# A change to a kernel

A Trainium2 kernel in raw Bass. Each change is traced through the code before it is run; then its result is given, and at the end why.

## The inputs

From the reference program:

~~~python
kernel_name = 'mk_vit_tower_d1_tok_img768_r4_7cfedf'
~~~

The reference program's inputs, by name, type and shape:

~~~text
x: float32 [64, 12, 224, 224]
L0_tok_channel_weights: float32 [12, 192]
L0_attn_w_qkv: float32 [192, 576]
L0_attn_w_proj: float32 [192, 192]
L0_attn_b_proj: float32 [192]
L0_ffn_router_w: float32 [8, 192]
L0_ffn_w1: float32 [8, 192, 768]
L0_ffn_b1: float32 [8, 768]
L0_ffn_w2: float32 [8, 768, 192]
L0_ffn_b2: float32 [8, 192]
~~~

## The kernel

This version passes the check below. Parts that the changes do not touch are left out, as marked.

~~~python
from contextlib import ExitStack
import numpy as np
import concourse.bass as bass
from concourse import mybir
ALU = mybir.AluOpType
ACT = mybir.ActivationFunctionType
F32 = mybir.dt.float32
F32R = mybir.dt.float32r
BF16 = mybir.dt.bfloat16
I32 = mybir.dt.int32
U32 = mybir.dt.uint32
AX = mybir.AxisListType
B, C, IMG, PATCH = 64, 12, 224, 16
G = IMG // PATCH
NTOK = G * G
E = 192
HEADS, HD = 12, 16
NE, FF = 8, 768
EPS = 1e-5
IPS = 4
# ... lines 21 to 27 stand in the diff
HV = HD + 1
NV = HEADS * HV
ATT = E + U
KA = (ATT + 1) // 2
KB = ATT - KA
RES = E + NE
ROW = E + NE + 1
T = 512
TP = T // 128
MC = FF // 128
KH = E // 2
KB1 = E - 128
# ... lines 40 to 48 stand in the diff
TAIL = (TILES - (STEPS - PRO) * TILES_PER_STEP) // TILES_PER_STEP
for _s in range(PRO, STEPS):
    assert 2 * NTOK * IPS * _s - T * (TILES_PER_STEP * (_s - PRO + 1) + 1) > NE * (T - 1)
assert 2 * NTOK * IPS * PRO - T > NE * (T - 1)
# ... lines 53 to 59 stand in the diff
    _C[_n] = (_W, _w)
    _W += _w
CONSTS = _W
def constants():
    c = np.zeros((128, CONSTS), np.float32)
    def put(name, a, rows):
# ... lines 66 to 72 stand in the diff
    put("block", np.kron(np.eye(IPS), np.ones((C, C))), w)
    first = np.zeros((U, NF))
    second = np.zeros((U, NF))
    once = np.ones(NF)
    for i in range(U):
        for k in range(i, U):
            f = FOFF[i] + k - i
            first[i, f] = second[k, f] = 1
            if i == k:
                once[f] = 0.5
    put("self", np.concatenate([first * once, second], 1), U)
    put("selg", np.concatenate([first * once, second, second * once, first], 1), U)
    e00 = np.zeros((U, U))
    e00[0, 0] = 1
    put("e00", e00, U)
    half = np.zeros((NF, NF))
    half[0, 0] = 0.5
    put("half", half, NF)
    wv = np.zeros((U, HEADS, HV))
    wv[0, :, HD] = 1
    put("wvinit", wv, U)
    put("iota", np.tile(np.arange(NE), (128, 1)), 128)
    put("base", np.tile(np.arange(NE) * CAP, (128, 1)), 128)
    t = np.arange(NT)
    put("ids", (t % IPS) * NTOK + (t // IPS) * TOK + np.arange(TOK)[:, None], TOK)
# ... lines 98 to 114 stand in the diff
    b2_d = nc.dram_tensor("b2_d", [NE, 3, E], BF16, kind="Internal").ap()
    with ExitStack() as ctx:
        def sb(name, shape, dt=F32):
            return ctx.enter_context(nc.sbuf_tensor(name, shape, dt))
        def sem(name):
            return ctx.enter_context(nc.semaphore(name))
        ps = ctx.enter_context(nc.psum_tensor("ps", [128, 8, 512], F32))
        cst = sb("cst", [128, CONSTS])
        tri = sb("tri", [TOK, 128], BF16)
        ones = sb("ones", [TOK, 128], BF16)
        mix = cst[0:IPS * C, _C["mixinit"][0]:_C["mixinit"][0] + 2 * IPS * C]
        gram = sb("gram", [C, C + IPS * C])
        cws = sb("cws", [C, E])
        cwc = sb("cwc", [C, E])
        cwT = sb("cwT", [KH, 2, U])
        rts = sb("rts", [NE, E])
        rtT = sb("rtT", [KH, 2, NE])
        small = sb("small", [C, 4])
# ... lines 133 to 135 left out
        resT = sb("resT", [KH, 4, KA])
        qk = sb("qk", [HD, 2, HEADS, U])
        amat = sb("amat", [U, HEADS, U])
        afac = sb("afac", [NF, 2, 2, NF])
        atmp = sb("atmp", [NF, 2, NF])
        score = sb("score", [NF, HEADS, NF])
        b2f = sb("b2f", [NE, 2, E])
# ... lines 143 to 151 stand in the diff
        newton = sb("newton", [TOK, 2, NT])
        phi = sb("phi", [TOK, NT, NF])
        gts = sb("gts", [U, IPS, NF])
        phiT = sb("phiT", [NF, NT * TOK])
        gws = sb("gws", [NF, IPS, NV])
        us = sb("us", [NF, HEADS, IPS, HV])
        rden = sb("rden", [TOK, 2, HEADS])
# ... lines 159 to 201 left out
        xh = sb("xh", [128, 3, T], F32R)
        xl = sb("xl", [128, 3, T], F32R)
        xb = sb("xb", [128, 3, T], F32R)
        hf = sb("hf", [128, 2, T])
        hh = sb("hh", [128, 3, T], F32R)
        hl = sb("hl", [128, 3, T], F32R)
        gmul = sb("gmul", [128, TP, NE])
        gate = sb("gate", [128, 3, TP])
        ys = sb("ys", [128, 3, TP, E])
        bmat = ys[0:U].rearrange("p a n e -> p (a n e)")[:, 0:HEADS * 2 * NF].rearrange("p (h f) -> p h f", h=HEADS)
        wqkv = w1r[0:KH].rearrange("p a f -> p (a f)")[:, 0:2 * 3 * E].rearrange("p (a f) -> p a f", a=2)
        def const(name, rows=128):
            o, w = _C[name]
            return cst[0:rows, o:o + w]
        d_cst, d_w, d_b2, d_pad = sem("d_cst"), sem("d_w"), sem("d_b2"), sem("d_pad")
        d_x = [sem(f"d_x{i}") for i in range(XSLOTS)]
        d_h1, d_scat, d_add = sem("d_h1"), sem("d_scat"), sem("d_add")
        d_rows = [sem(f"d_rows{i}") for i in range(3)]
# ... lines 220 to 229 stand in the diff
        def given(engine, name, ins):
            ins.then_inc(s_set[engine], 1)
        def set_wait(eng, engine, name):
            eng.wait_ge(s_set[engine], SETUP[engine].index(name) + 1)
        s_dve = sem("dve_step")
        s_dvs = sem("dve_setup")
# ... lines 236 to 243 stand in the diff
        s_gts, s_phTs = sem("moments_copied"), sem("phiT_copied")
        s_gw, s_gws = sem("gw_ready"), sem("gw_copied")
        s_u, s_us = sem("u_ready"), sem("u_copied")
        s_num, s_att = sem("num_ready"), sem("att_ready")
        s_turn, s_tA, s_tB = sem("att_turned"), sem("attT_by_act"), sem("attT_by_dve")
        s_res, s_h1 = sem("residual_ready"), sem("residual_copied")
        s_stored = sem("residual_stored")
        s_gap, s_th, s_norm = sem("gap_ready"), sem("tanh_ready"), sem("rows_normalised")
        s_mask, s_rank = sem("mask_ready"), sem("rank_ready")
        s_slots = sem("slots_ready")
        s_listed = sem("rows_listed")
        s_pick = sem("tile_picked")
        s_free = sem("tile_buffers_free")
        s_xt, s_xa, s_xd = sem("rows_turned"), sem("xT_by_act"), sem("xT_by_dve")
        s_w1h, s_w1l = sem("w1_high_ready"), sem("w1_low_ready")
        s_w2h, s_w2l = sem("w2_high_ready"), sem("w2_low_ready")
        s_h, s_hT, s_hl = sem("hidden_ready"), sem("hidden_gelu"), sem("hidden_low_ready")
        s_n, s_y, s_ys = sem("chunk_added"), sem("y_ready"), sem("y_scaled")
        s_gate = sem("gate_ready")
        s_avail = sem("lists_counted")
        s_waits = sem("waits_passed")
        s_ends = sem("list_ends_ready")
        NUMB, TURN, RESB = (1, 2, 0, 1), (2, 0, 1, 2), (0, 1, 2, 0)
        HB, XB = (3, 4, 5, 3, 5, 4), (4, 3)
        def yout(n):
            return ps[:, 6 + n // 2, (n % 2) * E:(n % 2 + 1) * E]
        def factors(h):
            return ps[0:NF, h % 6, 0:4 * NF].rearrange("p (a b f) -> p b a f", a=2, b=2)
# ... lines 272 to 278 stand in the diff
            for b, names in enumerate(ORDER if with_tiles else [STEP_ALONE]):
                for name in names:
                    before = name[0] == "<"
                    if name[before] in "LJZKMWXNYAF":
                        if with_tiles and name[before] in handlers:
                            handlers[name[before]](j + b - before, b - before,
                                                   *([int(name[before + 1:])] if name[before + 1:] else []))
                    elif name[0] == "P":
                        if with_step and pooling and "P" in handlers:
                            handlers["P"](s, part)
                        part += 1
                    elif with_step:
                        stage, quarter = (name.split(".") + [""])[0:2] if name[0] != "Q" else ("Q", name[1:])
                        if stage in handlers:
                            handlers[stage](s, *([int(quarter)] if quarter else []))
        def schedule(eng, handlers, prime=None, before_tail=None):
            with eng.Fori(0, PRO) as s:
                tiles_do(eng, handlers, s=s, with_tiles=False)
            if prime:
                prime()
            with eng.Fori(PRO, STEPS - 1) as s:
                tiles_do(eng, handlers, s=s, j=(s - PRO) * TILES_PER_STEP)
            s = STEPS - 1
            tiles_do(eng, handlers, s=s, j=(s - PRO) * TILES_PER_STEP, pooling=False)
            if before_tail:
                before_tail()
            with eng.Fori(0, TAIL) as i:
                tiles_do(eng, handlers, j=i * TILES_PER_STEP + (STEPS - PRO) * TILES_PER_STEP, with_step=False)
        def wait_first(eng, signal, value):
            eng.wait_ge(signal, value)
            eng.sem_inc(s_waits, 1)
        block = ctx.enter_context(nc.Block())
        @block.sync
        def _(sp):
# ... lines 313 to 320 stand in the diff
                (resB[E - KA:E - KA + C, 0:E], cw),
                (resB[E - KA + C:KB, 0:E], b_proj.rearrange("(a e) -> a e", a=1)),
                (b2f[:, 0, :], b2), (padi[:], padids),
            ]
            for dst, src in weights:
                sp.dma_start(dst, src).then_inc(d_w, 16)
# ... lines 327 to 333 stand in the diff
            sp.dma_start(out[TOKENS:TOKENS + T].rearrange("(p n) c -> p n c", n=TP),
                         pad[:, :, 0:E]).then_inc(d_pad, 16)
            set_wait(sp, "dve", "b2")
            sp.dma_start(b2_d, b2s[:]).then_inc(d_b2, 16)
# ... lines 338 to 345 stand in the diff
                wait_first(sp, s_pick, j + 1)
                e = sp.value_load(seli[0:1, buf, 0:1], min_val=0, max_val=NE - 1)
                row = sp.value_load(seli[0:1, buf, 1:2], min_val=0, max_val=IDLE)
                sp.wait_ge(s_free, j + 1)
                sp.wait_ge(s_listed, listed)
                w = d_rows[buf]
                sp.dma_start(xr[:, buf], rows_d[bass.ds(row, T)]
                             .rearrange("(p n) c -> p n c", n=TP)).then_inc(w, 16)
                sp.dma_start(b1s[:, buf], b1[bass.ds(e, 1)]
                             .rearrange("b p m -> p (b m)")).then_inc(w, 16)
                sp.dma_start(b2t[:, buf], b2_d[bass.ds(e, 1)]
                             .rearrange("b k c -> k (b c)")).then_inc(w, 16)
            def load_w1(j, buf, first=False):
                e = sp.value_load(seli[0:1, buf, 0:1], min_val=0, max_val=NE - 1)
                if not first:
                    sp.wait_ge(s_w1l, 2 * j)
                for dst, src in ((w1r[:, 0], w1[bass.ds(e, 1), 0:128]), (w1r[0:KB1, 1], w1[bass.ds(e, 1), 128:E]),
                                 (w1r[KB1:128, 1], w1[bass.ds(e, 1), 128:E])):
                    sp.dma_start(dst, src.rearrange("b p f -> p (b f)")).then_inc(d_w1, 16)
            def load_w2(j, buf, first=False):
                e = sp.value_load(seli[0:1, buf, 0:1], min_val=0, max_val=NE - 1)
                if not first:
                    sp.wait_ge(s_w2l, 2 * j)
                sp.dma_start(w2r[:], w2[bass.ds(e, 1)].rearrange("b (m p) f -> p (b m) f", p=128)).then_inc(d_w2, 16)
            listed = [None]
            steps_left = [True]
            def L(j, b):
                load_rows(j + 2, (b + 2) % 3, listed[0])
            def J(j, b):
                load_w1(j + 2, (b + 2) % 3)
            def K(j, b):
                load_w2(j + 1, (b + 1) % 3)
            def S10(s):
                sp.wait_ge(s_h1, s * IPS + IPS)
                for hf in range(2):
                    sp.dma_start(outv[bass.ds(s * IPS, IPS), :, hf].rearrange("b p e -> p b e"),
                                 h1s[:, hf * IPS:(hf + 1) * IPS, 0:E]).then_inc(d_h1, 16)
            handlers = {"P": P, "L": L, "J": J, "K": K, "S10": S10}
# ... lines 384 to 386 left out
            load_w1(0, 0, first=True)
            load_w2(0, 0, first=True)
# ... lines 389 to 393 left out
            steps_left[0] = False
# ... lines 395 to 398 left out
            for e in range(NE):
                end = sp.value_load(endi[0:1, e:e + 1], min_val=e * CAP,
                                    max_val=e * CAP + TOKENS)
                sp.dma_start(rows_d[bass.ds(end, T)].rearrange("(p n) c -> p n c", n=TP), pad[:]).then_inc(d_pad, 16)
# ... lines 403 to 411 left out
        @block.gpsimd
        def _(pool):
# ... lines 414 to 416 left out
            given("pool", "zeros", nc.gpsimd.memset(pad[:], 0.0))
# ... lines 418 to 421 left out
            nc.gpsimd.memset(cwT[:, :, 0:1], 0.0)
            given("pool", "fills", nc.gpsimd.memset(rstd1[:], 1.0))
            pool.wait_ge(d_w, 16 * 9)
            set_wait(pool, "pool", "zeros")
            given("pool", "pad", nc.gpsimd.tensor_copy(pad[:, :, ROW - 1:ROW].bitcast(I32), padi[:].unsqueeze(2)))
            def Q(s, q):
# ... lines 428 to 430 left out
                for t in (2 * q, 2 * q + 1):
                    for k in range(2):
                        pool.indirect_dma_start(
                            rows_d, bass.IndirectOffsetOnAxis(ap=sloti[:, k * NT + t:k * NT + t + 1], axis=0),
# ... lines 435 to 440 left out
            def A(j, b):
                wait_first(pool, s_ys, j * TP + 2 * TP)
                for n in range(TP):
                    pool.indirect_dma_start(
                        out, bass.IndirectOffsetOnAxis(ap=xr[:, b, n, ROW - 1:ROW].bitcast(I32), axis=0),
                        ys[:, b, n, :], None, compute_op=ALU.add).then_inc(d_add, 16)
            def F(j, b):
                pool.wait_ge(d_add, j * (16 * TP) + 2 * 16 * TP)
                pool.sem_inc(s_free, 1)
            def W(j, b, q):
# ... lines 451 to 454 left out
            def Z(j, b, q):
# ... lines 456 to 458 left out
            def prime():
                wait_first(pool, d_pad, 32)
                for n in range(TP):
                    pool.indirect_dma_start(
                        out, bass.IndirectOffsetOnAxis(ap=padi[:, n:n + 1], axis=0),
                        pad[:, n, 0:E], None, compute_op=ALU.add).then_inc(d_add, 16)
                W(-1, -1, 0)
                W(-1, -1, 1)
                Z(-1, -1, 0)
            schedule(pool, {"Q": Q, "A": A, "F": F, "W": W, "Z": Z}, prime=prime)
            F(TILES - 1, TILES - 1)
        @block.scalar
        def _(act):
            copy = nc.scalar.copy
            act.sem_inc(s_ys, TP)
            act.sem_inc(s_hT, 1)
            set_wait(act, "pe", "turned")
            turned = ps[0:KH, 1, 0:4 * KA].rearrange("p (a k) -> p a k", a=4)
            copy(resT[:, 0:2, :], turned[:, 0:2, :])
            given("act", "resT", copy(resT[:, 2:4, 0:KB], turned[:, 2:4, 0:KB]))
            set_wait(act, "pe", "logits")
            copy(resA[:, E:RES], ps[0:KA, 3, 0:NE])
            given("act", "logits", copy(resB[:, E:RES], ps[0:KB, 3, NE:2 * NE]))
            set_wait(act, "pe", "values")
            given("act", "values", copy(wv3[:, :, 0:HD], ps[0:U, 4, 0:E].rearrange("p (h d) -> p h d", h=HEADS)))
            set_wait(act, "pe", "qk")
            given("act", "qk", copy(qk[:].rearrange("p a h u -> p (a h u)"), ps[0:HD, 5, 0:2 * HEADS * U]))
            set_wait(act, "pe", "bmat")
            given("act", "bmat", copy(bmat.rearrange("p (a b) f -> p a (b f)", b=2), ps[0:U, 0:6, 0:4 * NF]))
            for h in range(HEADS):
                set_wait(act, "pe", f"factors{h}")
# ... lines 490 to 499 stand in the diff
                act.wait_ge(s_phT, s + 1)
                copy(phiT[:].rearrange("p (a b) -> p a b", a=2), ps[0:NF, 1:3, 0:IPS * TOK]).then_inc(s_phTs, 1)
            def S4(s):
                act.wait_ge(s_gw, s + 1)
                copy(gws[:].rearrange("p (a b) v -> p a (b v)", a=2), ps[0:NF, 0:2, 0:2 * NV]).then_inc(s_gws, 1)
            def S5(s):
                act.wait_ge(s_u, s + 1)
                hh = HEADS // 2
                w = hh * IPS * HV
                copy(us[:, 0:hh].rearrange("p h i v -> p (h i v)"), ps[0:NF, 2, 0:w])
                copy(us[:, hh:HEADS].rearrange("p h i v -> p (h i v)"), ps[0:NF, 0, 0:w]).then_inc(s_us, 1)
            def S7(s, g):
                act.wait_ge(s_turn, s * 4 + 2 * g + 1)
                copy(attA[:, g * IPS * TOK:(g + 1) * IPS * TOK],
                     ps[0:KA, TURN[2 * g], 0:IPS * TOK]).then_inc(s_tA, 1)
            def S8(s, q):
# ... lines 516 to 518 left out
                copy(h1s[:, 2 * q:2 * q + 2, :],
# ... lines 520 to 529 left out
            def M(j, b, m):
# ... lines 531 to 533 left out
                for dst in (hh[:, m % 3, :], hf[:, m % 2, :]):
                    last = nc.scalar.activation(dst, ps[:, HB[m], :], ACT.Gelu, bias=b1s[:, b, m:m + 1])
                last.then_inc(s_hT, 1)
            def W(j, b, q, first=False):
                cols = slice(q * FF // 2, (q + 1) * FF // 2)
                if not first:
# ... lines 540 to 542 left out
                copy(w1h[:, :, cols], w1r[:, :, cols]).then_inc(s_w1h, 1)
            def Z(j, b, q, first=False):
# ... lines 545 to 547 left out
                if not first:
                    act.wait_ge(s_n, nj * MC + 3 * q)
                copy(w2h[:, 3 * q:3 * q + 3], w2r[:, 3 * q:3 * q + 3]).then_inc(s_w2h, 1)
            def X(j, b, q):
                nb = (b + 1) % 3
                act.wait_ge(s_xt, j * 2 + q + 3)
                if q == 0:
                    copy(xh[:, nb], ps[:, XB[0], :]).then_inc(s_xa, 1)
                else:
                    copy(xb[KB1:128, nb], ps[KB1:128, XB[1], :]).then_inc(s_xa, 1)
            def Y(j, b):
# ... lines 559 to 561 left out
                        act.wait_ge(s_y, j + 1)
                    elif i == 2:
                        act.wait_ge(s_n, j * MC + MC + 3)
                    nc.scalar.activation(ys[:, b, i, :], yout(i), ACT.Copy,
                                         scale=gate[:, b, i:i + 1]).then_inc(s_ys, 1)
            def prime():
                W(-1, -1, 0, first=True)
                W(-1, -1, 1, first=True)
# ... lines 570 to 576 stand in the diff
            mm = nc.tensor.matmul
            ident = const("ident")
            pe.sem_inc(s_n, 3)
            def turn(dst, src):
                n = src.shape[0]
                return nc.tensor.transpose(dst, src, ident[0:n, 0:n])
            set_wait(pe, "dve", "router")
            for hf in range(2):
                cols = slice(hf * KH, (hf + 1) * KH)
                turn(ps[0:KH, 0, hf * C:(hf + 1) * C], cwc[:, cols])
                turn(ps[0:KH, 0, 64 + hf * NE:64 + (hf + 1) * NE], rts[:, cols])
                turn(ps[0:KH, 1, hf * KA:hf * KA + KA], resA[:, cols])
                last = turn(ps[0:KH, 1, (2 + hf) * KA:(2 + hf) * KA + KB], resB[:, cols])
            given("pe", "turned", last)
            set_wait(pe, "pool", "fills")
            set_wait(pe, "dve", "cwT")
            for hf in range(2):
                last = mm(ps[0:C, 2, 0:C], cwT[:, hf, 1:U], cwT[:, hf, 1:U], start=hf == 0, stop=hf == 1)
            given("pe", "gram", last)
            set_wait(pe, "dve", "gram")
            given("pe", "wide", mm(ps[0:C, 2, 64:64 + IPS * C], gram[:, 0:C], const("spread", C),
                                   start=True, stop=True))
# ... lines 599 to 604 stand in the diff
                for hf in range(2):
                    last = mm(ps[0:k, 3, r * NE:(r + 1) * NE], resT[:, 2 * r + hf, 0:k], rtT[:, hf, :],
                              start=hf == 0, stop=hf == 1)
            given("pe", "logits", last)
            for hf in range(2):
                last = mm(ps[0:U, 4, 0:E], cwT[:, hf, :], wqkv[:, hf, 2 * E:3 * E], start=hf == 0, stop=hf == 1)
            given("pe", "values", last)
            for a in range(2):
                for h in range(HEADS):
                    o = (a * HEADS + h) * U
                    for hf in range(2):
                        last = mm(ps[0:HD, 5, o:o + U], wqkv[:, hf, a * E + h * HD:a * E + (h + 1) * HD],
                                  cwT[:, hf, :], start=hf == 0, stop=hf == 1)
            given("pe", "qk", last)
            set_wait(pe, "act", "qk")
            for h in range(HEADS):
                last = mm(ps[0:U, 6, h * U:(h + 1) * U], qk[:, 0, h, :], qk[:, 1, h, :], start=True, stop=True)
            given("pe", "amat", last)
            set_wait(pe, "dve", "amat")
            for h in range(HEADS):
                last = mm(ps[0:U, h // 2, (h % 2) * 2 * NF:(h % 2 + 1) * 2 * NF], amat[:, h, :],
                          const("self", U), start=True, stop=True)
            given("pe", "bmat", last)
            set_wait(pe, "act", "bmat")
            selg = const("selg", U)
            for h in range(HEADS):
                if h >= 6:
                    set_wait(pe, "dve", f"score{h - 6}")
                for k in range(4):
                    last = mm(ps[0:NF, h % 6, k * NF:(k + 1) * NF], selg[:, k * NF:(k + 1) * NF],
                              bmat[:, h, (k % 2) * NF:(k % 2 + 1) * NF], start=True, stop=True)
# ... lines 636 to 653 stand in the diff
                for i in range(IPS):
                    for hf in range(2):
                        t = hf * IPS + i
                        last = mm(ps[0:U, 0, i * NF:(i + 1) * NF], phi[:, t, 0:U], phi[:, t, :],
                                  start=hf == 0, stop=hf == 1)
                last.then_inc(s_g, 1)
                for t in range(NT):
                    last = turn(ps[0:NF, 1 + t // IPS, (t % IPS) * TOK:(t % IPS + 1) * TOK], phi[:, t, :])
                last.then_inc(s_phT, 1)
            def S4(s):
                pe.wait_ge(s_gts, s + 1)
                pe.wait_ge(s_phTs, s + 1)
                for i in range(IPS):
                    last = mm(ps[0:NF, i // 2, (i % 2) * NV:(i % 2 + 1) * NV], gts[:, i, :],
                              const("wvinit", U), start=True, stop=True)
                last.then_inc(s_gw, 1)
            def S5(s):
                pe.wait_ge(s_gws, s + 1)
                for h in range(HEADS):
                    w = IPS * HV
                    bank, o = (2, h) if h < HEADS // 2 else (0, h - HEADS // 2)
                    last = mm(ps[0:NF, bank, o * w:(o + 1) * w].rearrange("p (i v) -> p i v", i=IPS),
                              score[:, h, :], gws[:, :, h * HV:(h + 1) * HV], start=True, stop=True)
                last.then_inc(s_u, 1)
            def S6(s, q):
# ... lines 679 to 682 left out
                for t in (2 * q, 2 * q + 1):
                    last = mm(ps[0:TOK, NUMB[q], (t % 2) * NV:(t % 2 + 1) * NV],
# ... lines 685 to 687 left out
            def S7(s, g):
# ... lines 689 to 696 left out
            def S8(s, q):
# ... lines 698 to 701 left out
                for t in (2 * q, 2 * q + 1):
                    o = ps[0:TOK, RESB[q], (t % 2) * RES:(t % 2 + 1) * RES]
                    mm(o, attA[:, t * TOK:(t + 1) * TOK], resA[:], start=True, stop=False)
                    last = mm(o, attB[:, t * TOK:(t + 1) * TOK], resB[:], start=False, stop=True)
                last.then_inc(s_res, 1)
            def S9(s):
                pe.wait_ge(s_mask, s + 1)
                w = (NT + 1) * NE
                mm(ps[:, 2, 0:w], tri[:], mask[:], start=True, stop=False)
                for k in range(1, NT + 1):
                    last = mm(ps[:, 2, k * NE:w], ones[:], mask[:, 0:w - k * NE], start=False, stop=k == NT)
                last.then_inc(s_rank, 1)
            def M(j, b, m):
# ... lines 715 to 727 left out
                for i, (w, r) in enumerate(parts):
                    last = mm(ps[:, HB[m], :], w, r, start=i == 0, stop=i == len(parts) - 1)
                last.then_inc(s_h, 1)
            def X(j, b, q, first=False):
# ... lines 732 to 734 left out
                if not first:
# ... lines 736 to 739 left out
            def N(j, b, m):
                if m % 3 == 0:
                    pe.wait_ge(s_w2l, j * 2 + 1 + m // 3)
                for n in range(TP):
                    cols = slice(n * 128, (n + 1) * 128)
                    if m == 0 and n % 2 == 0:
                        pe.wait_ge(s_ys, j * TP + n + 2)
                        mm(ps[:, 6 + n // 2, 0:2 * E].rearrange("p (a e) -> p a e", a=2), ones[0:3, :],
                           b2t[:, b, :].unsqueeze(1).to_broadcast([3, 2, E]), start=True, stop=False)
                    if n == 0:
                        pe.wait_ge(s_hl, j * MC + m + 3)
                    mm(yout(n), hh[:, m % 3, cols], w2h[:, m, :], start=False, stop=False)
                    mm(yout(n), hh[:, m % 3, cols], w2l[:, m, :], start=False, stop=False)
                    last = mm(yout(n), hl[:, m % 3, cols], w2h[:, m, :], start=False,
                              stop=m == MC - 1 and n % 2 == 1)
                    if m == MC - 1 and n == 1:
                        last.then_inc(s_y, 1)
                last.then_inc(s_n, 1)
# ... lines 758 to 764 stand in the diff
            V = nc.vector
            links = {"step": 45, "pick": 9, "gate": 1}
            own_sem = {"step": s_dve, "pick": s_dvp, "gate": s_dvg}
            pos_ = {k: 0 for k in links}
            def mark(ins, kind="step"):
                pos_[kind] += 1
                return ins.then_inc(own_sem[kind], 1)
            def own(i, kind="step", alone=False):
                wait = wait_first if alone else type(dve).wait_ge
                wait(dve, own_sem[kind], i * links[kind] + pos_[kind])
# ... lines 775 to 788 stand in the diff
                n_set[0] += 1
                ins.then_inc(s_dvs, 1)
                dve.wait_ge(s_dvs, n_set[0])
            dve.wait_ge(d_cst, 16)
            V.tensor_copy(base[:], const("base"))
            V.tensor_copy(cons[:], const("base"))
            V.tensor_copy(ids[:], const("ids", TOK))
            given("dve", "copies", V.tensor_copy(tri[:], const("tri", TOK)))
            dve.wait_ge(d_w, 16 * 9)
            link(V.tensor_reduce(small[:, 0:1], cws[:], AX.X, ALU.add))
            link(V.tensor_scalar(small[:, 1:2], small[:, 0:1], -1.0 / E, None, ALU.mult))
            given("dve", "cwc", V.tensor_scalar(cwc[:], cws[:], small[:, 1:2], None, ALU.add))
            link(V.tensor_reduce(smallr[:, 0:1], rts[:], AX.X, ALU.add))
            link(V.tensor_scalar(smallr[:, 1:2], smallr[:, 0:1], -1.0 / E, None, ALU.mult))
            given("dve", "router", V.tensor_scalar(rts[:], rts[:], smallr[:, 1:2], None, ALU.add))
            set_wait(dve, "pe", "turned")
            given("dve", "cwT", V.tensor_copy(cwT[:, :, 1:U], ps[0:KH, 0, 0:2 * C].rearrange("p (a c) -> p a c", a=2)))
            given("dve", "rtT", V.tensor_copy(rtT[:], ps[0:KH, 0, 64:64 + 2 * NE].rearrange("p (a c) -> p a c", a=2)))
            set_wait(dve, "pe", "gram")
            given("dve", "gram", V.tensor_scalar(gram[:, 0:C], ps[0:C, 2, 0:C], 1.0 / E, None, ALU.mult))
            set_wait(dve, "pe", "wide")
            given("dve", "wide", V.tensor_copy(gram[:, C:C + IPS * C], ps[0:C, 2, 64:64 + IPS * C]))
# ... lines 811 to 816 stand in the diff
                in1=const("e00", U).unsqueeze(1).to_broadcast([U, HEADS, U]), op0=ALU.mult, op1=ALU.add))
            set_wait(dve, "pool", "fills")
            for h in range(HEADS):
                for p in range(PARTS * h // HEADS, PARTS * (h + 1) // HEADS):
                    P(-1, p, first=True)
                set_wait(dve, "act", f"factors{h}")
                if h:
                    set_wait(dve, "dve", f"score{h - 1}")
                link(V.tensor_tensor(atmp[:], factors(h)[:, 0], afac[:, h % 2], ALU.mult))
                given("dve", f"score{h}", V.tensor_tensor(score[:, h, :], atmp[:, 0], atmp[:, 1], ALU.add))
            set_wait(dve, "dve", f"score{HEADS - 1}")
            given("dve", "score", V.tensor_scalar(score[0:1, :, 0:1], score[0:1, :, 0:1], 0.5, None, ALU.add))
# ... lines 829 to 832 left out
            given("dve", "b2", V.tensor_copy(b2s[:, 2], b2f[:, 0]))
            def inverse_root(s, y, v):
                mark(V.tensor_scalar(y.bitcast(I32), v.bitcast(I32), -0.5, float(0x5f3759df), ALU.mult, ALU.add))
                own(s)
                for _ in range(3):
                    mark(V.tensor_tensor(newton[:, 0], y, y, ALU.mult))
                    own(s)
                    mark(V.scalar_tensor_tensor(out=newton[:, 1], in0=newton[:, 0], scalar=-0.5, in1=v,
                                                op0=ALU.mult, op1=ALU.mult))
                    own(s)
                    mark(V.scalar_tensor_tensor(out=y, in0=newton[:, 1], scalar=1.5, in1=y,
                                                op0=ALU.add, op1=ALU.mult))
                    own(s)
            att_ch = att[:, :, E:E + C]
            def S2(s):
                dve.wait_ge(s_mix, s + 1)
                mixed = ps[0:TOK, 1, 0:192].rearrange("p (a b c) -> p a b c", a=2, b=2 * IPS)
                att4 = att_ch.rearrange("p (a b) c -> p a b c", a=2)
                mark(V.tensor_copy(att4, mixed[:, :, 0:IPS]))
                own(s)
                mark(V.tensor_tensor(prod[:].rearrange("p (a b) c -> p a b c", a=2), att4, mixed[:, :, IPS:2 * IPS],
                                     ALU.mult))
                own(s)
                mark(V.tensor_reduce(var1[:], prod[:], AX.X, ALU.add))
                own(s)
                mark(V.tensor_scalar(var1[:], var1[:], EPS, None, ALU.add))
                own(s)
                inverse_root(s, rstd1[:], var1[:])
                mark(V.tensor_tensor(phi[:, :, 1:U], att_ch, bc(rstd1[:], C), ALU.mult))
                own(s)
                for i in range(1, U):
                    last = V.tensor_tensor(phi[:, :, FOFF[i]:FOFF[i] + U - i], phi[:, :, i:U],
                                           phi[:, :, i:i + 1].to_broadcast([TOK, NT, U - i]), ALU.mult)
                last.then_inc(s_phi, 1)
            def S6(s, q):
# ... lines 868 to 871 left out
                mark(V.reciprocal(rden[:].unsqueeze(3), num[:, :, :, HD:HV]))
                own(s)
                V.tensor_tensor(att[:, 2 * q:2 * q + 2, 0:E].rearrange("p a (h d) -> p a h d", h=HEADS),
                                num[:, :, :, 0:HD], bc(rden[:], HD), ALU.mult).then_inc(s_att, 1)
            def S7(s, g):
# ... lines 877 to 879 left out
            def S8(s, q):
# ... lines 881 to 885 left out
            def S10(s):
# ... lines 887 to 892 left out
                V.tensor_scalar(var2[:].unsqueeze(2), mv[:, :, 1:2], EPS, None, ALU.add)
                V.tensor_tensor(gap[:].unsqueeze(2), top[:, :, 0:1], top[:, :, 1:2], ALU.subtract)
                mark(V.tensor_copy(idxf[:].rearrange("p k t -> p t k"), topi[:, :, 0:2]))
                own(s)
                mark(V.tensor_tensor(hot[:], bc(idxf[:].rearrange("p k t -> p (k t)"), NE),
                                     const("iota", TOK).unsqueeze(1).to_broadcast([TOK, 2 * NT, NE]), ALU.is_equal))
# ... lines 899 to 901 left out
            def R(s):
                inverse_root(s, rstd2[:], var2[:])
                V.scalar_tensor_tensor(out=shift2[:].unsqueeze(2), in0=mv[:, :, 0:1], scalar=-1.0,
                                       in1=rstd2[:].unsqueeze(2), op0=ALU.mult, op1=ALU.mult)
                V.tensor_tensor(gap[:], gap[:], rstd2[:], ALU.mult).then_inc(s_gap, 1)
            def S11(s):
                dve.wait_ge(s_listed, s + 1)
                mark(V.tensor_copy(rows[:, :, ROW - 1:ROW].bitcast(I32), ids[:].unsqueeze(2)))
                own(s)
                mark(V.tensor_scalar(ids[:], ids[:], float(IPS * NTOK), None, ALU.add))
                dve.wait_ge(s_th, s + 1)
                V.tensor_scalar(gk[:, 0], th[:], 0.5, 0.5, ALU.mult, ALU.add)
                mark(V.tensor_scalar(gk[:, 1], th[:], -0.5, 0.5, ALU.mult, ALU.add))
                own(s)
                mark(V.tensor_tensor(hotw[:], hot[:], bc(gk[:].rearrange("p k t -> p (k t)"), NE), ALU.mult))
                own(s)
                mark(V.tensor_tensor(rows[:, :, E:E + NE], hotw[:, 0:NT, :], hotw[:, NT:2 * NT, :], ALU.add))
            def S9(s):
                dve.wait_ge(s_rank, s + 1)
                own(s)
                mark(V.tensor_tensor(pos[:].rearrange("p (t e) -> p t e", t=NT),
                                ps[0:TOK, 2, 0:NT * NE].rearrange("p (t e) -> p t e", t=NT),
                                base[0:TOK].unsqueeze(1).to_broadcast([TOK, NT, NE]), ALU.add))
# ... lines 925 to 927 left out
                mark(V.tensor_tensor(hotw[:].rearrange("p (k t) e -> p k (t e)", k=2),
                                     hot[:].rearrange("p (k t) e -> p k (t e)", k=2),
                                     pos[:].unsqueeze(1).to_broadcast([TOK, 2, NT * NE]), ALU.mult))
# ... lines 931 to 939 left out
            def S1(s):
                pos_["step"] = 0
                if primed:
                    count_rows(s - PRO + 2)
            def L(j, b):
# ... lines 945 to 954 left out
                then(V.tensor_scalar(hotE[:, nb], const("iota"), pick[:, 0:1], None, ALU.is_equal))
                then(V.tensor_tensor(tmpE[:], hotE[:, nb], cons[:], ALU.mult))
                V.tensor_reduce(pick[:, 2:3], tmpE[:], AX.X, ALU.add)
                then(V.scalar_tensor_tensor(out=cons[:], in0=hotE[:, nb], scalar=float(T), in1=cons[:],
                                            op0=ALU.mult, op1=ALU.add))
                then(V.tensor_scalar(pick[:, 3:4], pick[:, 2:3], -1.0, float(IDLE), ALU.mult, ALU.add))
                then(V.scalar_tensor_tensor(out=pick[:, 4:5], in0=pick[:, 3:4], scalar=pick[:, 1:2],
                                            in1=pick[:, 2:3], op0=ALU.mult, op1=ALU.add))
# ... lines 963 to 965 left out
            def X(j, b, q, first=False):
                nb = (b + 1) % 3
                if q == 0:
# ... lines 969 to 971 left out
                    if not first:
                        dve.wait_ge(s_gate, j + 1)
                    mark(V.tensor_tensor(gmul[:], xr[:, nb, :, E:E + NE],
                                         hotE[:, nb].unsqueeze(1).to_broadcast([128, TP, NE]), ALU.mult), "gate")
# ... lines 976 to 982 left out
            def M(j, b, m):
                dve.wait_ge(s_hT, j * MC + m + 2)
                V.tensor_tensor(hl[:, m % 3, :], hf[:, m % 2, :], hh[:, m % 3, :].bitcast(F32),
                                ALU.subtract).then_inc(s_hl, 1)
            def prime():
                primed.append(True)
                count_rows(1)
                L(-2, -2)
                L(-1, -1)
                X(-1, -1, 0, first=True)
# ... lines 993 to 996 left out
            schedule(dve, {"P": P, "S1": S1, "S2": S2, "S6": S6, "S7": S7, "S8": S8, "S10": S10, "R": R,
                           "S11": S11, "S9": S9, "L": L, "M": M, "X": X},
# ... lines 999 to 1002 left out
def kernel(**inputs):
# ... lines 1004 to 1007 left out
    def give(name, a):
        arrays[name] = np.ascontiguousarray(a)
        args.append(nc.dram_tensor(name, arrays[name].shape, mybir.dt.from_np(arrays[name].dtype),
                                   kind="ExternalInput").ap())
    for name in _INS:
        a = np.asarray(inputs[name])
# ... lines 1014 to 1020 left out
    got = run(nc, [arrays], core_ids=[0]).results[0]["result"]
    return got[:TOKENS].reshape(B, NTOK, E)
~~~

## The check

Each version is built for the chip and then run in the instruction-level simulator with its race detector on. The run must end, and the outputs must be finite and agree with the reference within bounds. A version can fail by a data race, a semaphore race, a deadlock, NaN or inf, wrong values, a read of memory that it has not written, or a refusal by the build. The simulator fills memory that was never written with NaN and refuses most reads of bytes that still belong to an earlier tile.

## Change 1, to the kernel above

~~~diff
--- before.py
+++ after.py
@@ -21,7 +21,9 @@
 STEPS = B // IPS
 TOK = NTOK // 2
 NT = 2 * IPS
-ROWP = IMG // 2
+BC = 8
+ROWP = BC * G
+COLS = PATCH * IMG
 U = C + 1
 NF = U * (U + 1) // 2
 FOFF = [sum(U - a for a in range(i)) for i in range(U)]
@@ -40,9 +42,10 @@
 TOKENS = B * NTOK
 CAP = TOKENS + T
 IDLE = NE * CAP
-CHUNKS = 2 * IPS
-XSLOTS = 4
-CH = C // 2
+CHUNKS = IPS * C // BC
+XSLOTS = 3
+HALVES = 2
+JH = G // HALVES
 TILES_PER_STEP = 3
 PRO = 4
 TILES = 57
@@ -53,7 +56,7 @@
 assert TILES * T > 2 * TOKENS + NE * (T - 1)
 _C = {}
 _W = 0
-for _n, _w in (("ident", 128), ("rowsel", G), ("mixinit", 2 * IPS * C), ("spread", IPS * C), ("block", IPS * C),
+for _n, _w in (("ident", 128), ("rowof", G), ("mixinit", 2 * IPS * C), ("spread", IPS * C), ("block", IPS * C),
                ("self", 2 * NF), ("selg", 4 * NF),
                ("e00", U), ("half", NF), ("wvinit", NV), ("iota", NE), ("base", NE), ("ids", NT),
                ("tri", 128)):
@@ -66,7 +69,7 @@
         o, w = _C[name]
         c[:rows, o:o + w] = np.asarray(a, np.float32).reshape(rows, w)
     put("ident", np.eye(128), 128)
-    put("rowsel", np.arange(ROWP)[:, None] // (PATCH // 2) == np.arange(G), ROWP)
+    put("rowof", np.arange(ROWP)[:, None] % G == np.arange(G), ROWP)
     w = IPS * C
     put("mixinit", np.eye(w, 2 * w), w)
     put("spread", np.tile(np.eye(C), (1, IPS)), C)
@@ -98,17 +101,17 @@
     put("tri", np.arange(TOK)[:, None] < np.where(np.arange(128) < TOK, np.arange(128), 0), TOK)
     pad = np.arange(TOKENS, TOKENS + T, dtype=np.int32).reshape(128, TP)
     return c, pad
-STEP_ALONE = ("S1 S2 S3 S4 " + 21 * "P " + "S5 S6.0 S6.1 S6.2 S6.3 P P P P S7.0 S7.1 P P P P P P S8.0 P S8.1 P S8.2 P S8.3 P S10 "
-              "R P P V.0 V.1 V.2 V.3 S11 P P S9 P P P P P P P P P Q0 Q1 Q2 Q3").split()
+STEP_ALONE = ("S1 S2 S3 S4 P P P P P S5 S6.0 S6.1 S6.2 S6.3 P S7.0 S7.1 P S8.0 S8.1 S8.2 S8.3 P S10 "
+              "R P V.0 V.1 V.2 V.3 S11 P S9 P P Q0 Q1 Q2 Q3").split()
 ORDER = [
-    """S1 P P P P M0 P P M1 P Z1 K S2 M2 P P N0 M3 P P W0 X0 P <F N1 P S3 M4 L X1 P P N2 P S4 M5 P W1 J N3 Z0 P P S5
+    """S1 P M0 M1 Z1 K S2 M2 P N0 M3 W0 X0 P <F N1 S3 M4 L X1 N2 P S4 M5 W1 J N3 Z0 S5
        P""".split(),
-    """M0 P S6.0 <N4 P M1 <N5 P <Y Z1 <A S6.1 P K M2 S6.2 P N0 P M3 P S6.3 W0 S7.0 X0 P N1 S7.1 <F P M4 L P S8.0 X1 P P
-       N2 S8.1 P M5 P S8.2 W1 J N3 P S8.3 Z0 P P S10""".split(),
-    """M0 P <N4 R M1 <N5 P <Y Z1 <A K V.0 S11 M2 P S9 P N0 V.1 M3 V.2 W0 P <F X0 N1 V.3 P M4 Q0 P X1 P N2 Q1 M5 N3 N4 N5
-       Y L W1 Z0 Q2 J P P P Q3 A""".split(),
+    """M0 S6.0 <N4 M1 <N5 <Y Z1 <A S6.1 P K M2 S6.2 N0 M3 S6.3 W0 S7.0 X0 P N1 S7.1 <F M4 L S8.0 X1 P
+       N2 S8.1 M5 S8.2 W1 J N3 S8.3 Z0 P S10""".split(),
+    """M0 <N4 R M1 <N5 <Y Z1 <A K V.0 S11 M2 P S9 N0 V.1 M3 V.2 W0 <F X0 N1 V.3 M4 Q0 P X1 N2 Q1 M5 N3 N4 N5
+       Y L W1 Z0 Q2 J P Q3 A""".split(),
 ]
-PARTS = IPS * C
+PARTS = CHUNKS * HALVES
 assert STEP_ALONE.count("P") == sum(o.count("P") for o in ORDER) == PARTS
 def vit_layer(nc, x, cw, w_qkv, w_proj, b_proj, router, w1, b1, w2, b2, consts, padids, out):
     rows_d = nc.dram_tensor("rows_d", [IDLE + T, ROW], F32, kind="Internal").ap()
@@ -143,9 +146,10 @@
         b2s = sb("b2s", [NE, 3, E], BF16)
         pad = sb("pad", [128, TP, ROW])
         padi = sb("padi", [128, TP], I32)
-        xbuf = sb("xbuf", [ROWP, XSLOTS, CH, 2 * IMG])
-        red = sb("red", [ROWP, IPS, C, G])
-        pT = sb("pT", [IPS * C, G, G])
+        xbuf = sb("xbuf", [ROWP, XSLOTS, COLS])
+        red = sb("red", [ROWP, CHUNKS, G])
+        placed = sb("placed", [ROWP, CHUNKS, G, G])
+        mixk = sb("mixk", [ROWP, CHUNKS, 2 * IPS * C])
         prod = sb("prod", [TOK, NT, C])
         var1 = sb("var1", [TOK, NT])
         rstd1 = sb("rstd1", [TOK, NT])
@@ -220,10 +224,10 @@
         d_w1, d_w2 = sem("d_w1"), sem("d_w2")
         SETUP = {
             "pool": ["zeros", "fills", "pad"],
-            "dve": ["copies", "cwc", "router", "cwT", "rtT", "gram", "wide", "mix", "amat"]
+            "dve": ["copies", "cwc", "router", "cwT", "rtT", "gram", "wide", "mix", "mixk", "amat"]
                    + [f"score{h}" for h in range(HEADS)] + ["score", "b2"],
             "act": ["resT", "logits", "values", "qk", "bmat"] + [f"factors{h}" for h in range(HEADS)],
-            "pe": ["turned", "gram", "wide", "blocks", "logits", "values", "qk", "amat", "bmat"]
+            "pe": ["turned", "gram", "wide", "blocks", "mixk", "logits", "values", "qk", "amat", "bmat"]
                   + [f"factors{h}" for h in range(HEADS)],
         }
         s_set = {e: sem(f"set_{e}") for e in SETUP}
@@ -236,8 +240,7 @@
         s_dvp = sem("dve_pick")
         s_dvg = sem("dve_gate")
         s_pooled = sem("pooled")
-        s_psum1 = sem("rows_summed")
-        s_pT = sem("pT_ready")
+        s_placed = sem("pooled_placed")
         s_mix = sem("mix_ready")
         s_phi = sem("phi_ready")
         s_g, s_phT = sem("moments_ready"), sem("phiT_turned")
@@ -272,7 +275,7 @@
         def tile_landed(j, buf):
             return (j - buf) * 16 + 48
         wv3 = const("wvinit", U).rearrange("p (h v) -> p h v", h=HEADS)
-        xv = x.rearrange("b c (p r) w -> b p c (r w)", r=2)
+        xv = x.rearrange("b c (i r) w -> (b c i) (r w)", r=PATCH)
         outv = out[0:TOKENS].rearrange("(b h p) e -> b p h e", h=2, p=TOK)
         def tiles_do(eng, handlers, s=None, j=None, with_tiles=True, with_step=True, pooling=True):
             part = 0
@@ -313,8 +316,7 @@
             sp.dma_start(cst[:], consts).then_inc(d_cst, 16)
             def load_chunk(s, k):
                 sp.dma_start(xbuf[:, k % XSLOTS],
-                             xv[bass.ds(s * IPS + k // 2, 1), :, CH * (k % 2):CH * (k % 2) + CH]
-                             .rearrange("b p c w -> p (b c) w")).then_inc(d_x[k % XSLOTS], 16)
+                             xv[bass.ds(s * (CHUNKS * ROWP) + k * ROWP, ROWP)]).then_inc(d_x[k % XSLOTS], 16)
             weights = [
                 (cws[:], cw), (wqkv, w_qkv.rearrange("(h p) f -> p h f", p=KH)), (rts[:], router),
                 (resA[:, 0:E], w_proj[0:KA]), (resB[0:E - KA, 0:E], w_proj[KA:E]),
@@ -327,7 +329,7 @@
             for k in range(XSLOTS):
                 load_chunk(0, k)
             for k in range(CHUNKS):
-                sp.wait_ge(s_pooled, CH * (k + 1))
+                sp.wait_ge(s_pooled, HALVES * (k + 1))
                 load_chunk((k + XSLOTS) // CHUNKS, (k + XSLOTS) % CHUNKS)
             set_wait(sp, "pool", "pad")
             sp.dma_start(rows_d[IDLE:IDLE + T].rearrange("(p n) c -> p n c", n=TP), pad[:]).then_inc(d_pad, 16)
@@ -338,8 +340,8 @@
             sp.wait_ge(d_b2, 16)
             sp.wait_ge(d_pad, 32)
             def P(s, p):
-                k = p // CH + XSLOTS
-                if p % CH == CH - 1 and (k < CHUNKS or steps_left[0]):
+                k = p // HALVES + XSLOTS
+                if p % HALVES == HALVES - 1 and (k < CHUNKS or steps_left[0]):
                     sp.wait_ge(s_pooled, s * PARTS + PARTS + p + 1)
                     load_chunk(s + 1 + k // CHUNKS, k % CHUNKS)
             def load_rows(j, buf, listed):
@@ -490,10 +492,6 @@
                 if h >= 2:
                     set_wait(act, "dve", f"score{h - 2}")
                 given("act", f"factors{h}", copy(afac[:, h % 2], factors(h)[:, 1]))
-            def S1(s):
-                act.wait_ge(s_psum1, s + 1)
-                copy(pT[:].rearrange("p i j -> p j i"),
-                     ps[0:IPS * C, 0, 0:NTOK].rearrange("p (j i) -> p j i", j=G)).then_inc(s_pT, 1)
             def S3(s):
                 act.wait_ge(s_g, s + 1)
                 copy(gts[:].rearrange("p i f -> p (i f)"), ps[0:U, 0, 0:IPS * NF]).then_inc(s_gts, 1)
@@ -570,7 +568,7 @@
                 X(-1, -1, 0)
                 X(-1, -1, 1)
                 Z(-1, -1, 0, first=True)
-            schedule(act, {"S1": S1, "S3": S3, "S4": S4, "S5": S5, "S7": S7, "S8": S8, "V": V, "M": M, "W": W, "Z": Z,
+            schedule(act, {"S3": S3, "S4": S4, "S5": S5, "S7": S7, "S8": S8, "V": V, "M": M, "W": W, "Z": Z,
                            "X": X, "Y": Y}, prime=prime)
         @block.tensor
         def _(pe):
@@ -599,6 +597,12 @@
             set_wait(pe, "dve", "wide")
             given("pe", "blocks", mm(ps[0:IPS * C, 2, 128:128 + IPS * C], const("spread", C), gram[:, C:C + IPS * C],
                                      start=True, stop=True))
+            set_wait(pe, "dve", "mix")
+            for k in range(CHUNKS):
+                last = mm(ps[0:ROWP, 6 + k // 3, (k % 3) * 2 * IPS * C:(k % 3 + 1) * 2 * IPS * C],
+                          ident[0:IPS * C, BC * k:BC * k + BC].unsqueeze(2).to_broadcast([IPS * C, BC, G]), mix,
+                          start=True, stop=True)
+            given("pe", "mixk", last)
             set_wait(pe, "dve", "rtT")
             set_wait(pe, "act", "resT")
             for r, k in ((0, KA), (1, KB)):
@@ -636,18 +640,12 @@
                 given("pe", f"factors{h}", last)
             set_wait(pe, "dve", "b2")
             def S1(s):
-                pe.wait_ge(s_pooled, s * PARTS + PARTS)
-                lhs = red[:].rearrange("p i c j -> p (i c) j")
-                for jj in range(G):
-                    last = mm(ps[0:IPS * C, 0, jj * G:(jj + 1) * G], lhs[:, :, jj], const("rowsel", ROWP),
-                              start=True, stop=True)
-                last.then_inc(s_psum1, 1)
-            def S2(s):
-                pe.wait_ge(s_pT, s + 1)
+                pe.wait_ge(s_placed, s * 2 + 2)
                 for hf in range(2):
-                    last = mm(ps[0:TOK, 1, hf * 96:(hf + 1) * 96],
-                              pT[:, hf * G // 2:(hf + 1) * G // 2, :].rearrange("p i j -> p (i j)"), mix,
-                              start=True, stop=True)
+                    for k in range(CHUNKS):
+                        last = mm(ps[0:TOK, 1, hf * 96:(hf + 1) * 96],
+                                  placed[:, k, hf * G // 2:(hf + 1) * G // 2, :].rearrange("p i j -> p (i j)"),
+                                  mixk[:, k], start=k == 0, stop=k == CHUNKS - 1)
                 last.then_inc(s_mix, 1)
             def S3(s):
                 pe.wait_ge(s_phi, s + 1)
@@ -758,7 +756,7 @@
             def prime():
                 X(-1, -1, 0, first=True)
                 X(-1, -1, 1, first=True)
-            schedule(pe, {"S1": S1, "S2": S2, "S3": S3, "S4": S4, "S5": S5, "S6": S6, "S7": S7, "S8": S8,
+            schedule(pe, {"S1": S1, "S3": S3, "S4": S4, "S5": S5, "S6": S6, "S7": S7, "S8": S8,
                           "S9": S9, "M": M, "X": X, "N": N}, prime=prime)
         @block.vector
         def _(dve):
@@ -775,14 +773,22 @@
             def bc(ap, n):
                 return ap.unsqueeze(len(ap.shape)).to_broadcast(list(ap.shape) + [n])
             def P(s, p, first=False):
-                k, c = p // CH, p % CH
-                if p == 0 and not first:
-                    dve.wait_ge(s_psum1, s + 1)
-                if c == 0:
+                k, h = p // HALVES, p % HALVES
+                if h == 0:
                     dve.wait_ge(d_x[k % XSLOTS], (s + 1) * (16 * CHUNKS // XSLOTS) + 16 * (k // XSLOTS) + 16)
-                V.tensor_reduce(red[:, k // 2, CH * (k % 2) + c, :],
-                                xbuf[:, k % XSLOTS, c, :].rearrange("p (r j w) -> p j r w", r=2, j=G),
+                V.tensor_reduce(red[:, k, JH * h:JH * h + JH],
+                                xbuf[:, k % XSLOTS].rearrange("p (r j w) -> p j r w", r=PATCH, j=G)[:, JH * h:JH * h + JH],
                                 AX.XY, ALU.add).then_inc(s_pooled, 1)
+                if p % (PARTS // 2) == PARTS // 2 - 1:
+                    q = p // (PARTS // 2)
+                    n = CHUNKS // 2
+                    dve.wait_ge(s_pooled, (s + 1) * PARTS + p + 1)
+                    if not first:
+                        dve.wait_ge(s_mix, s + 1)
+                    V.tensor_tensor(placed[:, n * q:n * q + n],
+                                    red[:, n * q:n * q + n].unsqueeze(2).to_broadcast([ROWP, n, G, G]),
+                                    const("rowof", ROWP).unsqueeze(1).unsqueeze(3).to_broadcast([ROWP, n, G, G]),
+                                    ALU.mult).then_inc(s_placed, 1)
             dve.sem_inc(s_hl, 2)
             n_set = [0]
             def link(ins):
@@ -811,6 +817,9 @@
             set_wait(dve, "pe", "blocks")
             given("dve", "mix", V.tensor_tensor(mix[:, IPS * C:2 * IPS * C], ps[0:IPS * C, 2, 128:128 + IPS * C],
                                                 const("block", IPS * C), ALU.mult))
+            set_wait(dve, "pe", "mixk")
+            given("dve", "mixk", V.tensor_copy(mixk[:].rearrange("p (a k) n -> p a (k n)", a=2),
+                                               ps[0:ROWP, 6:8, 0:3 * 2 * IPS * C]))
             set_wait(dve, "pe", "amat")
             given("dve", "amat", V.scalar_tensor_tensor(
                 out=amat[:], in0=ps[0:U, 6, 0:HEADS * U].rearrange("p (h u) -> p h u", h=HEADS), scalar=HD ** -0.5,
~~~

### Trace

1. Hunks in order.
 - Constants: ROWP = 8*14 = 112, COLS = 3584, CHUNKS = 48/8 = 6, XSLOTS = 3, HALVES = 2, JH = 7. "rowsel" becomes "rowof".
 - STEP_ALONE, ORDER and PARTS (6*2 = 12) are rewritten.
 - Buffers: xbuf is reshaped, red shrinks, pT goes, `placed` and `mixk` arrive.
 - SETUP gains "mixk" for dve and pe.
 - s_psum1 and s_pT go, s_placed arrives.
 - xv, load_chunk, the initial load loop and the sync handler P change indices.
 - ACT loses S1.
 - PE gains setup matmuls into banks 6 and 7. Its S1 and S2 merge into one S1 that writes bank 1.
 - DVE P reduces halves and builds `placed`. DVE setup copies `mixk` out of banks 6:8.

2. P counts. STEP_ALONE: 5 before S5, then 1 after S6.3, 1 after S7.1, 1 after S8.3, 1 after R, 1 after S11, 2 after S9, so 12. ORDER: 5 + 4 + 3 = 12. The assert holds.

3. Loads. Rows of xv are (b c i), 168 per image and 672 per step, and 6*112 = 672. Chunk k, partition p holds pair 8k + p//14 and grid row p%14. The first loop waits for s_pooled at 2, 4, ..., 12, then loads chunks 3, 4, 5 of step 0 and 0, 1, 2 of step 1. In the loop, P(0,1) has k = 3, waits 14, and loads step 1 chunk 3 into slot 0, whose previous chunk (step 1, k = 0) is parts 13 and 14. On DVE, d_x waits are (s+1)*32 + 16*(k//3) + 16: s = -1 gives 16 then 32, s = 0 gives 48 then 64. Each slot gets two loads per step, and the next is issued only after the previous one was pooled. These agree. The loops around the steps_left lines are partly left out, but the form of the condition is unchanged.

4. Reduction shapes. `[:, JH * h:JH * h + JH]` picks [112, 7, 16, 16], and XY gives [112, 7] for `red[:, k, 7h:7h+7]`. The in-engine read-after-write is a concern, since the skill's VectorE page says the DRAIN does not make it safe. `dve.wait_ge(s_pooled, (s + 1) * PARTS + p + 1)` closes it: p = 5 at s = -1 waits 6, p = 11 waits 12, p = 5 at s = 0 waits 18, each the exact total issued.

5. Does `placed` get overwritten while PE reads it? DVE waits `s_mix >= s+1` before building step s+1, and PE increments s_mix on the last S1 matmul of step s. PE S1(s) waits `s_placed, s * 2 + 2`, met by the two builds of step s made one step earlier (setup for s = 0, where 12 P calls run, one per head). No circle arises: S1 heads the step on PE, while p = 5 comes mid-step on DVE. red has DVE as its only reader now, and DVE's next `s_pooled` wait after each build covers that build before its part of red is rewritten, so the removed s_psum1 wait is not missed.

6. Arithmetic. placed[p,k,i,j] = red[p,k,j] * (p%14 == i). mixk[p,k,:] should be mix[8k + p//14]. The broadcast `ident[0:48, 8k:8k+8]` over 14 columns gives M = 112 with column p selecting row 8k + p//14, so it is. Summing over p and k yields the sum over pairs of pooled times mix, tokens ordered i*14+j, halves of 98. That equals the old result. The 3-D stationary operand has one partition dim and two element dims, within the 4-D operand pattern the skill's SBUF page describes. Output is 96 columns at 0, 96, 192 of banks 6 and 7, each inside a bank. The six-matmul groups in S1 run one after the other (hf = 0 finishes before hf = 1 starts), so the start flag clearing the bank's bits harms nothing.

7. Bank 1 in the merged S1. It used to be written only after ACT's pT copy; that wait is gone. Earlier users of bank 1 in step s-1 are the S8.1 residual and S6.3. ACT copies them to h1s, DVE's S10 statistics and routing feed s_mask, and PE S9 waits `s_mask, s + 1` before the next S1. The exact wait in DVE S10 is left out, but routing data can only come from that residual. DVE's reads of `mixed` precede s_phi, which PE S3 awaits before it writes bank 1. No fault is seen.

8. Space. xbuf is 43008 bytes in both. red + pT were 2688 + 784; red + placed + mixk are 336 + 4704 + 2304. Growth is 3872 bytes, and the total cannot be formed because buffer lines are left out.

9. Setup order. SETUP dve: mix, mixk, amat, matching the issued order. SETUP pe: blocks, mixk, logits, matching too. PE waits dve "mix", which needs pe "blocks", already issued. No deadlock.

10. Who guards banks 6 and 7 afterwards? PE writes six products, `ps[0:ROWP, 6 + k // 3, ...]`, and signals "mixk". DVE then runs `V.tensor_copy(mixk..., ps[0:ROWP, 6:8, 0:288])`. Meanwhile PE goes on: `set_wait(pe, "dve", "rtT")` is count 5 of the dve list, earlier than mixk. Then `set_wait(pe, "act", "resT")`, logits to bank 3, values to bank 4, qk to bank 5, `set_wait(pe, "act", "qk")`, and then amat, `mm(ps[0:U, 6, h * U:(h + 1) * U], ...)`, into bank 6, columns 0 to 155, partitions 0 to 12.

11. Could the "act qk" wait carry the DVE copy along? ACT up to qk waits only pe turned, logits, values and qk; none of the printed lines there waits on dve. PE's highest dve wait is "mix", count 8, while mixk is count 9. The first PE wait above that is `set_wait(pe, "dve", "amat")`, after the amat matmuls. So nothing orders the DVE read of bank 6 before the PE write of the same bytes. Some 50 small matmuls lie between, so the values may well survive, but time is no order. The skill's PSUM page says a TensorE write and a VectorE read on one bank and quadrant must be kept apart by a semaphore.

12. Remaining places. mixk is read in S1 after PE waited for dve amat and b2, so the copy is complete. rowof is in cst, awaited by DVE through d_cst.

13. Weighing. Pipeline counts, shapes and values hold. The one fault is the unordered pair in setup: the DVE copy of mixk from bank 6 against the amat matmuls into bank 6. It is present in every build, and a race detector should meet it early. Forecast: a data race on PSUM bank 6.

Verdict before the run: it fails with a data race (chance of passing: 6 in 100).

### Result

The version was refused by the build.

~~~text
AssertionError: matmul: the stationary operand (lhsT) lowers to [[1340, 48], [1, 8], [0, 14]], which must be a [K, M] pattern with exactly one free dimension (got 3 dims including the partition dim); slice or rearrange lhsT so its free dims merge (the compiler back end: "RHS AP can only have one free dimension")
  line 1029, in kernel: vit_layer(nc, *args)
  line 573, in vit_layer: @block.tensor
  line 602, in _: last = mm(ps[0:ROWP, 6 + k // 3, (k % 3) * 2 * IPS * C:(k % 3 + 1) * 2 * IPS * C],
~~~

## Trying a fix

The refused operand is the lhsT of the mixk matmul: [1340, 48] is 48 partitions of cst, [1, 8] eight ident columns, [0, 14] the repeat that unsqueeze(2).to_broadcast adds. The steps 1 and 0 cannot merge, so two free dimensions remain where the stationary operand may have one. Step 6 accepted that pattern. A repair that keeps these 112 columns as the stationary operand needs them materialised. `placed` can hold them: its first real write comes in the heads loop, after DVE waits for pe "mixk". A DVE copy before "mix" fills eight rows of 14 per chunk, which merge to 112. The new S1 slices of placed already merge. Steps 10 and 11 found another fault, hidden by this refusal: amat overwrites bank 6 unordered with the mixk copy; PE must wait for dve "mixk".

~~~diff
--- before.py
+++ after.py
@@ -601,5 +601,5 @@
             for k in range(CHUNKS):
                 last = mm(ps[0:ROWP, 6 + k // 3, (k % 3) * 2 * IPS * C:(k % 3 + 1) * 2 * IPS * C],
-                          ident[0:IPS * C, BC * k:BC * k + BC].unsqueeze(2).to_broadcast([IPS * C, BC, G]), mix,
+                          placed[0:IPS * C, k, 0:BC, :].rearrange("p i j -> p (i j)"), mix,
                           start=True, stop=True)
             given("pe", "mixk", last)
@@ -622,4 +622,5 @@
             given("pe", "qk", last)
             set_wait(pe, "act", "qk")
+            set_wait(pe, "dve", "mixk")
             for h in range(HEADS):
                 last = mm(ps[0:U, 6, h * U:(h + 1) * U], qk[:, 0, h, :], qk[:, 1, h, :], start=True, stop=True)
@@ -815,4 +816,7 @@
             set_wait(dve, "pe", "wide")
             given("dve", "wide", V.tensor_copy(gram[:, C:C + IPS * C], ps[0:C, 2, 64:64 + IPS * C]))
+            V.tensor_copy(placed[0:IPS * C, :, 0:BC, :],
+                          const("ident", IPS * C)[:, 0:IPS * C].rearrange("p (k c) -> p k c", k=CHUNKS)
+                          .unsqueeze(3).to_broadcast([IPS * C, CHUNKS, BC, G]))
             set_wait(dve, "pe", "blocks")
             given("dve", "mix", V.tensor_tensor(mix[:, IPS * C:2 * IPS * C], ps[0:IPS * C, 2, 128:128 + IPS * C],
~~~

The stationary operand becomes 48 partitions by one run of 112. PE's wait for dve "mix" covers the earlier DVE copy, and DVE's wait for pe "mixk" keeps the first pooling writes behind PE's reads. The new wait, count 9, orders amat after the bank 6 copy; DVE reaches it without amat, so no circle forms. No buffer is added. The main risk is a later fault in the steady pipeline, partly in left-out lines, that the refusal hid. Chance of passing: 80 in 100.

The patched version passed the check.

The pass bears out the cause: with the columns written out in memory the build accepts the mixk matmuls, and the patched version, not run on a chip, passes the check. The patch cures the fault and keeps the change. The code needs the wait before amat, but no run tested it alone. The printed lines show no other place to mend.

## Why change 1 failed

The rule comes from the message, which quotes the compiler back end: a matmul's stationary operand has one free dimension. Before the change, `lhs[:, :, jj]` walked the merged pair dimension with one constant step, and the `pT` slice was flattened over adjacent rows, so both kept the rule.

On a chip. The build refuses this version, so no program exists and nothing reaches a chip.

The trace in hindsight. Step 6 is the false step: "The 3-D stationary operand has one partition dim and two element dims, within the 4-D operand pattern". It took the general limit of an operand for the rule of a matmul's stationary side. The printed code gave a hint: the merged `S1` flattens its stationary slice with `.rearrange("p i j -> p (i j)")`, and the broadcast in PE's `N` stands on the moving side, `b2t[:, b, :].unsqueeze(1).to_broadcast([3, 2, E])`.

The race of steps 10 and 11 follows from the code, but no run shows it: the build stopped first, and the patched version already orders the two accesses to bank 6. Step 13 called this race the one fault, said that the shapes hold, and forecast a data race, though a refusal by the build precedes any race.

Step 7 also has false details, which did not decide the result. It lists only S8.1 and S6.3 as users of bank 1, though `NUMB` gives it to S6.0 too and ACT's `S7` reads `TURN[2]`, which is 1. It lets ACT copy S6.3's output to `h1s`, though the numerators are consumed by DVE's `S6`.

To carry over. When a change feeds a matmul's stationary operand from a broadcast or a multi-dim view, write out its [step, count] pairs and check that the free dims merge into one. Do this apart from the moving operand, and before weighing faults that need a run.
